# A change to a kernel

A Trainium2 kernel in raw Bass. Each change is traced through the code before it is run; then its result is given, and at the end why.

## The inputs

From the reference program:

~~~python
kernel_name = 'mk_seq_postln_d4_jaxref_r8_f6d7b0'
~~~

The reference program's inputs, by name, type and shape:

~~~text
L0_attn_X: float32 [8, 512, 128]
L0_attn_W_in: float32 [128, 384]
L0_attn_b_in: float32 [384]
L0_attn_W_out: float32 [128, 128]
L0_attn_b_out: float32 [128]
L0_attn_gamma: float32 [128]
L0_attn_beta: float32 [128]
L0_ffn_gate_w: float32 [8, 128]
L0_ffn_expert_bias: float32 [8]
L0_ffn_w1: float32 [8, 128, 352]
L0_ffn_w2: float32 [8, 352, 128]
L0_ffn_w3: float32 [8, 128, 352]
L1_attn_W_attn: float32 [128, 384]
L1_attn_b_attn: float32 [384]
L1_attn_W_proj: float32 [128, 128]
L1_attn_b_proj: float32 [128]
L1_attn_temperature: float32 [1]
L1_ffn_w1_w: float32 [512, 128]
L1_ffn_w1_s: float32 [512]
L1_ffn_w2_w: float32 [512, 128]
L1_ffn_w2_s: float32 [512]
L1_ffn_h1_w: float32 [512, 512]
L1_ffn_h1_s: float32 [512]
L1_ffn_h2_w: float32 [512, 512]
L1_ffn_h2_s: float32 [512]
L1_ffn_w3_w: float32 [128, 512]
L1_ffn_w3_s: float32 [128]
L2_attn_wq: float32 [128, 128]
L2_attn_wk: float32 [128, 128]
L2_attn_wv: float32 [128, 128]
L2_ffn_router: float32 [128, 8]
L2_ffn_experts_gate: float32 [8, 128, 64]
L2_ffn_experts_up: float32 [8, 128, 64]
L2_ffn_experts_down: float32 [8, 64, 128]
L2_ffn_shared_gate: float32 [128, 128]
L2_ffn_shared_up: float32 [128, 128]
L2_ffn_shared_down: float32 [128, 128]
L3_attn_Wqkv: float32 [128, 384]
L3_attn_Wo: float32 [128, 128]
L3_attn_bo: float32 [128]
L3_ffn_router_w: float32 [8, 128]
L3_ffn_w1: float32 [8, 512, 128]
L3_ffn_b1: float32 [8, 512]
L3_ffn_w2: float32 [8, 128, 512]
L3_ffn_b2: float32 [8, 128]
~~~

## The kernel

This version passes the check below. Parts that the changes do not touch are left out, as marked.

~~~python
import concourse.bass as bass
from concourse import mybir
from contextlib import ExitStack, contextmanager
FP32 = mybir.dt.float32
F32R = mybir.dt.float32r
ACT = mybir.ActivationFunctionType
ALU = mybir.AluOpType
AX = mybir.AxisListType
B, S, D = 8, 512, 128
P = 128
NT = S // P
H, DH = 16, 8
HG = 4
NG = H // HG
NGRP = B * NG
R = 32
EPS = 1e-5
SHIFT = 3 * DH
def within(index, count):
    return not isinstance(index, int) or 0 <= index < count
@contextmanager
def cleared(nc, semaphores):
    yield
    with nc.Block() as block:
        @block.sync
        def _(sp):
# ... lines 27 to 35 left out
    nc.vector.tensor_scalar(var_eps[:, :], mean_var[:, :, 1], EPS, None, ALU.add).then_inc(ready, 1)
def attention_phase(nc, name, x_sb, dram, const, rope, causal, alibi, pre_norm, residual, prefetch):
    ctx, used = ExitStack(), []
    with ctx:
        def sb(label, shape, dt=FP32):
            return ctx.enter_context(nc.sbuf_tensor(f"{name}_{label}", shape, dt))
        def sem(label):
            used.append(ctx.enter_context(nc.semaphore(f"{name}_{label}")))
# ... lines 44 to 50 stand in the diff
        exp_scale = 1.0 if alibi else DH ** -0.5
        w_qkv = sb("w_qkv", [P, 3 * D])
        w_out = sb("w_out", [P, D])
        b_out = sb("b_out", [P, D])
        b_qkv = sb("b_qkv", [P, 3 * D]) if has_bias else None
        tables = sb("tables", [P, 2, NT, D]) if rope else None
        q_scale = sb("q_scale", [P, 1]) if alibi else None
        gamma = sb("gamma", [P, 2]) if pre_norm else None
        x_in = sb("x_in", [P, NT, D])
# ... lines 60 to 66 left out
        bias_cols = sb("bias_cols", [P, NG * NT * HG * 2]) if alibi else None
        v_stage = sb("v_stage", [P, 2, NT, D])
        v_heads = sb("v_heads", [P, NT, H, R])
        q_cat = [sb(f"q_cat{i}", [P, NT, HG, R]) for i in range(NCAT)]
        k_cat = [sb(f"k_cat{i}", [P, NT, HG, R]) for i in range(NCAT)]
        k_maskT = [sb(f"k_maskT{i}", [P, HG, S], F32R) for i in range(NG)]
        qT = [sb(f"qT{i}", [P, S], F32R) for i in range(2)]
        q_shiftT = [sb(f"q_shiftT{i}", [P, S], F32R) for i in range(2)]
        probs = [sb(f"probs{i}", [P, HG, PL]) for i in range(2)]
        neg_max = [sb(f"neg_max{i}", [P, NT, HG]) for i in range(2)]
        outT = sb("outT", [P, S])
        r_sum = sb("r_sum", [P, NT, HG])
        heads = sb("heads", [P, NT, D])
        headsT = sb("headsT", [P, S])
        y = sb("y", [P, NT, D])
        stats = sb("stats", [P, NT, 6])
        stats0 = y[:, :, :].rearrange("p t c -> p (t c)")[:, 0:6 * B * NT].rearrange("p (t k) -> p t k", k=6)
        mean_var = sb("mean_var", [P, NT, 2])
        var_eps = sb("var_eps", [P, NT])
        rstd = sb("rstd", [P, NT])
# ... lines 87 to 96 stand in the diff
        columns_set = sem("columns_set")
        x_in_ready = sem("x_in_ready")
        xT_psum, xT_ready = sem("xT_psum"), sem("xT_ready")
        qkv_psum, qkv_ready = sem("qkv_psum"), sem("qkv_ready")
        q_rotated, k_rotated = sem("q_rotated"), sem("k_rotated")
        passed = sem("passed")
        cats_ready = sem("cats_ready")
        v_ready = sem("v_ready")
        kT_psum, kT_ready = sem("kT_psum"), sem("kT_ready")
        qT_psum, qT_ready = sem("qT_psum"), sem("qT_ready")
        s1_psum, max_done = sem("s1_psum"), sem("max_done")
        shift_ready = sem("shift_ready")
        qs_psum, qs_ready = sem("qs_psum"), sem("qs_ready")
        st_psum, exp_done = sem("st_psum"), sem("exp_done")
        acc_psum, outT_ready = sem("acc_psum"), sem("outT_ready")
        out_psum, heads_ready = sem("out_psum"), sem("heads_ready")
        hT_psum, hT_ready = sem("hT_psum"), sem("hT_ready")
        y_psum, y_ready = sem("y_psum"), sem("y_ready")
        var_ready, rstd_ready = sem("var_ready"), sem("rstd_ready")
        ctx.enter_context(cleared(nc, used))
# ... lines 117 to 125 stand in the diff
            at = UNITS * g + q - LAG
            return at // UNITS, at % UNITS // NT, at % NT
        @block.sync
        def _(sp):
            tiles = {"w_qkv": w_qkv, "w_out": w_out, "b_out": b_out, "b_qkv": b_qkv,
                     "gamma": gamma, "q_scale": q_scale, "bias_cols": bias_cols}
            for key in dram["loads"]:
                sp.dma_start(tiles[key][:, :], dram[key]).then_inc(loaded, 16)
# ... lines 134 to 139 left out
        def run(engine, body):
            body(0)
            body(1)
            with engine.Fori(2, B) as b:
                body(b)
            body(B)
            body(B + 1)
# ... lines 147 to 176 stand in the diff
                            if q == 0:
                                pe.wait_ge(kT_ready, G + 1)
                                pe.wait_ge(qT_ready, G + 1)
                            if later(n, 2):
                                pe.wait_ge(max_done, n - 1)
                            k_len = P * (t + 1) if causal else S
                            m = nc.tensor.matmul(s1[t % 2][:, 0:k_len], qT[g % 2][:, t * P:(t + 1) * P],
                                                 k_maskT[g][:, j, 0:k_len], start=True, stop=not causal)
                            if causal:
                                m = nc.tensor.matmul(s1[t % 2][:, t * P:k_len], ident_r[:, :], mask_qk[:, :],
                                                     start=False, stop=True)
# ... lines 188 to 203 stand in the diff
                                m = nc.tensor.matmul(bank[:, 0:P], ident_r[:, :], mask_kq[:, :], start=False, stop=True)
                            m.then_inc(st_psum, 1)
                        if q in V_AT and within(G - 2, NGRP):
# ... lines 207 to 216 stand in the diff
                                m = nc.tensor.matmul(
                                    acc[R * j:R * j + R, S - lens[kt]:S], v_heads[:, kt, (g - 2) % NG * HG + j, :],
                                    probs[g % 2][:, j, offs[kt]:offs[kt] + lens[kt]],
                                    start=(kt == 0), stop=(kt == NT - 1), tile_position=(0, R * j))
                            if kt == NT - 1:
# ... lines 222 to 253 stand in the diff
            act.wait_ge(loaded, ALL_LOADED)
            def body(b):
                g0 = (b - 1) * NG
# ... lines 257 to 263 stand in the diff
                            nc.scalar.activation(q_shiftT[(g - 1) % 2][:, :], misc[:, :], ACT.Copy).then_inc(qs_ready, 1)
                        hg, j, kt = second_pass(g, q)
                        GU = g0 + hg
                        if within(GU, NGRP):
                            n = GU * UNITS + NT * j + kt
                            act.wait_ge(st_psum, n + 1)
# ... lines 270 to 298 stand in the diff
                            if pre_norm:
                                nc.scalar.activation(xT[:, :], misc[:, :], ACT.Identity, bias=gamma[:, 1:2],
# ... lines 301 to 307 stand in the diff
                            nc.scalar.activation(headsT[:, :], misc[:, :], ACT.Copy).then_inc(hT_ready, 1)
            run(act, body)
        @block.gpsimd
        def _(pool):
            pool.wait_ge(loaded, ALL_LOADED)
            if pre_norm:
                pool.wait_ge(stats0_ready, 1)
# ... lines 315 to 323 left out
            def stack(b, g):
                G = b * NG + g
                q, k = (qk_rot[:, n, :, g * HG * DH:(g + 1) * HG * DH].rearrange("p t (j d) -> p t j d", j=HG)
                        for n in range(2))
                qc, kc = q_cat[g % NCAT], k_cat[g % NCAT]
# ... lines 329 to 331 left out
                if later(G, NCAT):
                    pool_wait(qs_psum, G - NCAT + 1)
# ... lines 334 to 340 left out
            def rotate_keys(b):
                pool_wait(qkv_ready, (b + 1) * NT)
# ... lines 343 to 348 left out
            def place_v(b, slot):
                if later(b, 1):
                    pool_wait(acc_psum, b * NG)
# ... lines 352 to 370 left out
        def _(dve):
            V = nc.vector
            for c in q_cat + k_cat:
                V.memset(c[:, :, :, :], 0.0)
            dve.drain()
            for c in q_cat:
                V.memset(c[:, :, :, SHIFT + 2:SHIFT + 4], 1.0)
            for c in k_cat:
# ... lines 379 to 381 left out
            if alibi:
                cols = bias_cols[:, :].rearrange("p (g t j r) -> p g t j r", g=NG, t=NT, j=HG)
                for g in range(NG):
                    V.tensor_copy(k_cat[g][:, :, :, SHIFT + 2:SHIFT + 4], cols[:, g])
                    V.tensor_scalar(q_cat[g][:, :, :, SHIFT + 4:SHIFT + 6], cols[:, g], -1.0, None, ALU.mult)
# ... lines 387 to 400 left out
            def rows_in(b):
                if later(b, 1):
                    dve.wait_ge(xT_psum, b)
                if not pre_norm:
                    V.tensor_copy(x_in[:, :, :], x_sb[:, bass.ts(b, NT), :]).then_inc(x_in_ready, 1)
                    return
                for t in range(NT):
                    tt = b * NT + t
                    m = V.tensor_scalar(x_in[:, t, :], x_sb[:, tt, :], norm0[:, tt, 0:1], rstd0[:, tt, :],
                                        ALU.subtract, ALU.mult)
                m.then_inc(x_in_ready, 1)
            def take_qkv(b, t):
                dve.wait_ge(qkv_psum, b * NT + t + 1)
                if t == 0 and later(b, 1):
                    dve.wait_ge(k_rotated, b)
                if t == 0 and later(b, 2):
                    dve.wait_ge(v_ready, b - 1)
                v_dst = v_stage[:, b % 2, t, :]
                if has_bias:
                    V.tensor_tensor(qk[:, t, :, :], misc[:, 0:2 * D], b_qkv[:, 0:2 * D], ALU.add)
                    V.tensor_tensor(v_dst, misc[:, 2 * D:3 * D], b_qkv[:, 2 * D:3 * D], ALU.add).then_inc(qkv_ready, 1)
                else:
                    V.tensor_copy(qk[:, t, :, :], misc[:, 0:2 * D])
                    V.tensor_copy(v_dst, misc[:, 2 * D:3 * D]).then_inc(qkv_ready, 1)
            def rotate_queries(b, piece):
                if piece == 0:
                    if later(b, 1):
                        dve.wait_ge(cats_ready, b * NG)
                    dve.wait_ge(qkv_ready, (b + 1) * NT)
                    if rope:
                        V.tensor_tensor(qk_rot[:, 0, :, :], qk[:, :, 0, :], tables[:, 0, :, :], ALU.mult)
                    else:
                        V.tensor_scalar(qk_rot[:, 0, :, :], qk[:, :, 0, :], q_scale[:, 0:1], None,
                                        ALU.mult).then_inc(q_rotated, 1)
                elif rope and piece < 3:
                    o = piece - 1
                    V.tensor_tensor(q_tmp[:, :, o::2], qk[:, :, 0, 1 - o::2], tables[:, 1, :, o::2], ALU.mult)
                elif rope:
                    dve.drain()
                    V.tensor_tensor(qk_rot[:, 0, :, :], qk_rot[:, 0, :, :], q_tmp[:, :, :], ALU.add).then_inc(q_rotated, 1)
                elif piece == 1:
                    V.tensor_copy(qk_rot[:, 1, :, :], qk[:, :, 1, :]).then_inc(k_rotated, 1)
            def heads_out(b, g, G):
# ... lines 444 to 450 stand in the diff
                V.tensor_tensor(
                    heads[:, :, hg * HG * DH:(hg + 1) * HG * DH].rearrange("p t (j d) -> p t j d", j=HG),
                    slots[:, :, :, 0:DH], r_sum[:, :, :].unsqueeze(3).to_broadcast([P, NT, HG, DH]),
                    ALU.mult).then_inc(heads_ready, 1)
            def add_and_norm(a, step):
                if step == 0:
                    dve.wait_ge(y_psum, a + 1)
                    V.scalar_tensor_tensor(y[:, :, :], x_sb[:, bass.ts(a, NT), :], residual, misc_t, ALU.mult,
                                           ALU.add).then_inc(y_ready, 1)
                if step == 1:
                    dve.drain()
                    V.tensor_tensor(y[:, :, :], y[:, :, :], b_out[:, :].unsqueeze(1).to_broadcast([P, NT, D]), ALU.add)
                if step in (2, 3):
                    if step == 2:
                        dve.drain()
                    for t in (2 * step - 4, 2 * step - 3):
                        V.bn_stats(stats[:, t, :], y[:, t, :])
                if step == 4:
                    dve.drain()
                    for t in range(NT):
                        V.bn_aggr(mean_var[:, t, :], stats[:, t, :])
                if step == 5:
                    dve.drain()
                    V.tensor_scalar(var_eps[:, :], mean_var[:, :, 1], EPS, None, ALU.add).then_inc(var_ready, 1)
            def body(b):
                g0 = (b - 1) * NG
                for g in range(NG):
                    G = g0 + g
                    for q in range(UNITS):
                        if (g, q) == (0, 1) and within(b, B):
                            rows_in(b)
                        if within(G, NGRP):
                            j, t = q // NT, q % NT
                            V_in = s1[t % 2][:, 0:P * (t + 1) if causal else S]
                            dve.wait_ge(s1_psum, G * UNITS + q + 1)
                            V.tensor_reduce(neg_max[g % 2][:, t, j:j + 1], V_in, AX.X, ALU.max,
                                            negate=True).then_inc(max_done, 1)
                            if q == UNITS - 1:
                                dve.drain()
                                qc = q_cat[g % NCAT]
                                V.tensor_copy(qc[:, :, :, SHIFT].bitcast(F32R), neg_max[g % 2][:, :, :])
                                dve.drain()
                                V.tensor_tensor(qc[:, :, :, SHIFT + 1], neg_max[g % 2][:, :, :], qc[:, :, :, SHIFT],
                                                ALU.subtract).then_inc(shift_ready, 1)
                        if q == 2 and within(G - 3, NGRP):
# ... lines 496 to 507 stand in the diff
                                            rstd[:, t:t + 1], ALU.subtract, ALU.mult)
            run(dve, body)
            dve.drain()
E8, TOP = 8, 2
HID0 = 352
KT0 = [128, 128, 96]
HT3 = 4
# ... lines 515 to 559 left out
def experts_phase(nc, kind, x_sb, weights, const, I, loaded_now):
    ctx, used = ExitStack(), []
    with ctx:
        def sb(label, shape, dt=FP32):
            return ctx.enter_context(nc.sbuf_tensor(f"{kind}_{label}", shape, dt))
        def pb(label, shape=(P, S)):
            return ctx.enter_context(nc.psum_tensor(f"{kind}_{label}", list(shape), FP32))
        def sem(label):
            used.append(ctx.enter_context(nc.semaphore(f"{kind}_{label}")))
# ... lines 569 to 571 left out
        ident, neg_half = const["ident"], const["neg_half"]
        router, rank = sb("router", [P, E8]), sb("rank", [P, NT * E8])
        small = [(router, f"{kind}_router"), (rank, "rank_rows")]
        if m0:
# ... lines 576 to 582 left out
            UNITS, STEPS = E8 * len(KT0), E8
            x_scaled = [sb(f"x_scaled{i}", [P, NT, D]) for i in range(2)]
            xeT = [sb(f"xeT{i}", [P, S]) for i in range(2)]
            outT = sb("outT", [P, S])
            hid = [sb(f"hid{i}", [P, S]) for i in range(len(KT0))]
            xe_bank, accT = pb("xe_bank"), pb("accT")
        if m2:
# ... lines 590 to 592 left out
            UNITS = STEPS = E8 // 2 + 1
            hid = [sb(f"hid{i}", [P, S]) for i in range(UNITS)]
# ... lines 595 to 597 left out
        if m3:
# ... lines 599 to 602 left out
            UNITS, STEPS = E8 * HT3, E8 + 1
            hid = [[sb(f"hid{i}_{j}", [P, S]) for j in range(HT3)] for i in range(2)]
            hid_bank = [pb(f"hid_bank{i}") for i in range(4)]
            out_banks = [pb(f"out_bank{i}") for i in range(2)]
            acc = sb("acc", [P, NT, D])
# ... lines 608 to 610 left out
        misc = pb("misc")
        misc_t = misc[:, :].rearrange("p (t c) -> p t c", t=NT)
        logits = misc[:, 0:NT * E8].rearrange("p (t e) -> p t e", t=NT)
        x_in, xT_new, xT = sb("x_in", [P, NT, D]), sb("xT_new", [P, S]), sb("xT", [P, S])
# ... lines 615 to 623 left out
        x_in_ready, xT_psum, xT_new_ready = sem("x_in_ready"), sem("xT_psum"), sem("xT_new_ready")
# ... lines 625 to 631 left out
        acc_psum, outT_ready = sem("acc_psum"), sem("outT_ready")
# ... lines 633 to 636 left out
        ctx.enter_context(cleared(nc, used))
        block = ctx.enter_context(nc.Block())
# ... lines 639 to 642 left out
        def _(sp):
# ... lines 644 to 647 left out
        def some(index, count):
            return within(index, count)
        @block.tensor
        def _(pe):
            pe.wait_ge(loaded, ALL_LOADED)
            last = [None]
            def take_misc():
                if last[0] is not None:
                    pe.wait_ge(*last[0])
            def transposes(views_, full, done):
                take_misc()
                for t in range(NT):
                    m = nc.tensor.transpose(views_[t][0], views_[t][1], ident[:, :])
                m.then_inc(full, 1)
                last[0] = done
            def front(c, s):
                if s == 1 and some(c, B):
                    pe.wait_ge(x_in_ready, c + 1)
                    transposes([(misc_t[:, t, :], x_in[:, t, :]) for t in range(NT)], xT_psum, (xT_new_ready, c + 1))
                if s == 2 and some(c, B):
                    take_misc()
# ... lines 669 to 672 left out
                    last[0] = (logits_read, c + 1)
            def coefficients_down(m):
                pe.wait_ge(now_ready, m + 1)
                transposes([(misc[0:E8, t * P:(t + 1) * P], coef_now[:, t, :]) for t in range(NT)],
                           coefT_psum, (coefT_ready, m + 1))
            def products_m0(m, k, E):
                e, ht = k // 3, k % 3
                n = m * UNITS + k
# ... lines 681 to 684 left out
                for w, bank in ((w1, g_bank), (w3, u_bank)):
                    last_mm = nc.tensor.matmul(bank[k % 2][0:KT0[ht], :], w[:, e, ht * P:ht * P + KT0[ht]],
                                               xeT[e % 2][:, :], start=True, stop=True)
                last_mm.then_inc(hid_psum, 1)
            def second_m0(m, k):
                e, ht = k // 3, k % 3
                pe.wait_ge(hid_ready, m * UNITS + k + 1)
                if k == 0 and (not isinstance(m, int) or m >= 1):
                    pe.wait_ge(outT_ready, m)
                mm = nc.tensor.matmul(accT[:, :], w2[0:KT0[ht], e, ht, :], hid[ht][0:KT0[ht], :],
                                      start=(k == 0), stop=(k == UNITS - 1))
                mm.then_inc(hid_used, 1)
            def body_m0(c):
                m = c - 1
                if not isinstance(c, int):
                    last[0] = (logits_read, c)
                for s in range(STEPS):
                    E = m * E8 + s
                    for ht in range(3):
# ... lines 704 to 706 left out
                        if ht == 1 and some(E + 1, B * E8):
# ... lines 708 to 710 left out
                            for t in range(NT):
                                mm = nc.tensor.transpose(xe_bank[:, t * P:(t + 1) * P], x_scaled[(s + 1) % 2][:, t, :],
                                                         ident[:, :])
# ... lines 714 to 716 left out
                    if s == 1 and some(c - 2, B):
                        pe.wait_ge(outT_ready, c - 1)
                        transposes([(misc_t[:, t, :], outT[:, t * P:(t + 1) * P]) for t in range(NT)],
                                   y_psum, (y_read, c - 1))
                    front(c, s)
                if some(m, B):
                    second_m0(m, UNITS - 1)
            def body_m2(c):
                m = c - 1
                if not isinstance(c, int):
                    last[0] = (logits_read, c)
                def second(k):
                    pe.wait_ge(hid_ready, m * UNITS + k + 1)
                    if k == 0 and (not isinstance(m, int) or m >= 1):
                        pe.wait_ge(outT_ready, m)
                    mm = nc.tensor.matmul(out_bank[:, :], down[:, k, :], hid[k][:, :], start=(k == 0), stop=(k == UNITS - 1))
# ... lines 733 to 735 left out
                for s in range(STEPS):
                    n = m * UNITS + s
                    if some(m, B):
                        if not isinstance(n, int) or n >= 2:
                            pe.wait_ge(hid_ready, n if s == 0 else n - 1)
                        for w, bank in ((gate, g_bank), (up, u_bank)):
                            mm = nc.tensor.matmul(bank[s % 2][:, :], w[:, s, :], xT[:, :], start=True, stop=True)
# ... lines 743 to 753 left out
                    if s == 1 and some(c - 2, B):
                        pe.wait_ge(outT_ready, c - 1)
                        transposes([(misc_t[:, t, :], y_T[:, t * P:(t + 1) * P]) for t in range(NT)],
                                   y_psum, (y_read, c - 1))
                    front(c, s)
                if some(m, B):
                    second(UNITS - 1)
            def body_m3(c):
                m = c - 1
                if not isinstance(c, int):
                    last[0] = (logits_read, c)
                if some(m, B):
                    coefficients_down(m)
                for s in range(STEPS):
                    for i in range(HT3):
                        k = HT3 * s + i
                        if s < E8 and some(m, B):
                            n = m * UNITS + k
# ... lines 772 to 775 left out
                        if s >= 1 and some(m, B):
                            e, E = s - 1, m * E8 + s - 1
                            if i == 0:
                                pe.wait_ge(act_done, m * UNITS + HT3 * s)
                                if not isinstance(E, int) or E >= 2:
                                    pe.wait_ge(out_read, E - 1)
                            for kt in range(HT3):
                                mm = nc.tensor.matmul(out_banks[e % 2][:, i * D:(i + 1) * D],
                                                      hid[e % 2][kt][:, i * P:(i + 1) * P], w2[:, e, kt, :],
                                                      start=(kt == 0), stop=(kt == HT3 - 1))
                            if i == NT - 1:
                                mm.then_inc(hid_used, 1)
                    if s == 0 and some(m, B):
                        take_misc()
                        for t in range(NT):
                            mm = nc.tensor.matmul(misc_t[:, t, :], coefT[:, t * P:(t + 1) * P], b2[:, :],
                                                  start=True, stop=True)
                        mm.then_inc(base_psum, 1)
                        last[0] = (base_read, m + 1)
# ... lines 795 to 803 left out
        def _(act):
            act.wait_ge(loaded, ALL_LOADED)
            def front(c, s):
                if s == 1 and some(c, B):
                    act.wait_ge(xT_psum, c + 1)
                    if not m0 and (not isinstance(c, int) or c >= 1):
                        act.wait_ge(now_ready, c)
                    nc.scalar.activation(xT_new[:, :], misc[:, :], ACT.Copy).then_inc(xT_new_ready, 1)
                if s == 3 and some(c, B):
                    act.wait_ge(logits_read, c + 1)
                    nc.scalar.activation(prob[:, :, :], prob[:, :, :], ACT.Exp).then_inc(exp_ready, 1)
            def body(c):
                m = c - 1
                if not m0 and some(m, B):
                    act.wait_ge(coefT_psum, m + 1)
                    nc.scalar.activation(coefT[:, :], misc[0:E8, :], ACT.Copy).then_inc(coefT_ready, 1)
                for s in range(STEPS):
                    if m0:
                        E = m * E8 + s
                        for ht in range(3):
                            k = 3 * s + ht
                            n = m * UNITS + k
                            if k == 1 and some(c - 2, B):
                                act.wait_ge(acc_done, UNITS * (c - 1))
                                if not isinstance(c, int) or c - 2 >= 1:
                                    act.wait_ge(y_psum, c - 2)
                                nc.scalar.activation(outT[:, :], accT[:, :], ACT.Copy).then_inc(outT_ready, 1)
# ... lines 831 to 836 left out
                            if ht == 1 and some(E + 1, B * E8):
# ... lines 838 to 840 left out
                                nc.scalar.activation(xeT[(s + 1) % 2][:, :], xe_bank[:, :], ACT.Copy).then_inc(xeT_ready, 1)
                    if m2:
                        n = m * UNITS + s
                        if s == 0 and some(c - 2, B):
                            act.wait_ge(acc_done, UNITS * (c - 1))
                            if not isinstance(c, int) or c - 2 >= 1:
                                act.wait_ge(y_psum, c - 2)
                            nc.scalar.activation(y_T[:, :], out_bank[:, :], ACT.Copy).then_inc(outT_ready, 1)
# ... lines 849 to 853 left out
                        if s < E8 // 2 and some(m, B):
                            v = m * (E8 // 2) + s
                            act.wait_ge(c_psum, v + 1)
                            if not isinstance(v, int) or v >= 1:
                                act.wait_ge(hid_ready, m * UNITS + s)
                            nc.scalar.activation(c_rows[:, :], c_bank[:, :], ACT.Copy).then_inc(c_read, 1)
                    if m3 and s < E8:
                        for i in range(HT3):
                            k = HT3 * s + i
                            n = m * UNITS + k
# ... lines 864 to 879 left out
        def _(pool):
# ... lines 881 to 886 left out
        def _(dve):
# ... lines 888 to 890 left out
            def route(c):
# ... lines 892 to 905 left out
                for chosen in (best, second):
# ... lines 907 to 916 left out
                    if chosen is best:
# ... lines 918 to 944 left out
            def rows_in(c):
                if some(c, B):
                    if not isinstance(c, int) or c >= 1:
                        dve.wait_ge(xT_psum, c)
                    nc.vector.tensor_copy(x_in[:, :, :], x_sb[:, bass.ts(c, NT), :]).then_inc(x_in_ready, 1)
# ... lines 950 to 957 left out
            def tail(c, s):
                if s == 1 and some(c - 2, B):
                    x_rows = x_sb[:, bass.ts(c - 2, NT), :]
                    if not m3:
                        dve.wait_ge(y_psum, c - 1)
                        nc.vector.tensor_tensor(y[:, :, :], misc_t, x_rows, ALU.add).then_inc(y_read, 1)
# ... lines 964 to 971 left out
            def body(c):
                m = c - 1
                if not m0 and some(m, B):
                    dve.wait_ge(xT_new_ready, m + 1)
                    if not isinstance(m, int) or m >= 1:
                        dve.wait_ge(hid_psum, m * UNITS)
# ... lines 978 to 980 left out
                if m3:
                    if some(c - 2, B):
                        dve.drain()
                        nc.vector.tensor_copy(y[:, :, :], acc[:, :, :])
                        dve.drain()
                for s in range(STEPS):
                    if s == 0:
                        rows_in(c)
                    if m0:
                        E = m * E8 + s
                        for ht in range(3):
                            k = 3 * s + ht
                            n = m * UNITS + k
# ... lines 994 to 1001 left out
                    if m2 and some(m, B):
                        n = m * UNITS + s
# ... lines 1004 to 1015 left out
                    if m3 and some(m, B):
                        if s == 0:
                            dve.wait_ge(base_psum, m + 1)
                            nc.vector.tensor_tensor(acc[:, :, :], misc_t, x_sb[:, bass.ts(m, NT), :],
                                                    ALU.add).then_inc(base_read, 1)
                        else:
                            dve.drain()
                            dve.wait_ge(hid_used, m * E8 + s)
                            for t in range(NT):
                                mm = nc.vector.scalar_tensor_tensor(
                                    acc[:, t, :], out_banks[(s - 1) % 2][:, t * D:(t + 1) * D],
                                    coef[:, m * NT + t, s - 1:s], acc[:, t, :], ALU.mult, ALU.add)
# ... lines 1028 to 1036 left out
def ffn1_phase(nc, x_sb, weights, const, I, loaded_now):
    ctx, used = ExitStack(), []
    with ctx:
        def sb(label, shape, dt=FP32):
            return ctx.enter_context(nc.sbuf_tensor(f"f1_{label}", shape, dt))
        def sem(label):
            used.append(ctx.enter_context(nc.semaphore(f"f1_{label}")))
# ... lines 1044 to 1050 left out
        ident, neg_half = const["ident"], const["neg_half"]
        x_in, xT = sb("x_in", [P, NT, D]), sb("xT", [P, S])
# ... lines 1053 to 1057 left out
        banks = [ctx.enter_context(nc.psum_tensor(f"f1_bank{i}", [P, S], FP32)) for i in range(6)]
        misc = ctx.enter_context(nc.psum_tensor("f1_misc", [P, S], FP32))
        out_bank = ctx.enter_context(nc.psum_tensor("f1_out_bank", [P, S], FP32))
        out_t = out_bank[:, :].rearrange("p (t c) -> p t c", t=NT)
        loaded = sem("loaded")
        x_in_ready, xT_psum, xT_ready = sem("x_in_ready"), sem("xT_psum"), sem("xT_ready")
# ... lines 1064 to 1068 left out
        ctx.enter_context(cleared(nc, used))
        block = ctx.enter_context(nc.Block())
# ... lines 1071 to 1073 left out
        def _(sp):
# ... lines 1075 to 1077 left out
        def _(pe):
            pe.wait_ge(loaded, ALL_LOADED)
            def transpose_x(c):
                pe.wait_ge(x_in_ready, c + 1)
                for t in range(NT):
                    m = nc.tensor.transpose(misc[:, t * P:(t + 1) * P], x_in[:, t, :], ident[:, :])
                m.then_inc(xT_psum, 1)
            def first(c):
                pe.wait_ge(xT_ready, c + 1)
                for o in range(HT1):
# ... lines 1088 to 1090 left out
                    for w, bank in ((w1, 0), (w2, 1)):
                        m = nc.tensor.matmul(banks[2 * (o % 2) + bank][:, :], w[:, o * P:(o + 1) * P], xT[:, :],
# ... lines 1093 to 1130 left out
        def _(act):
            act.wait_ge(loaded, ALL_LOADED)
            def copy_xT(c):
                act.wait_ge(xT_psum, c + 1)
                if not isinstance(c, int) or c >= 1:
                    act.wait_ge(gu_psum, c * HT1)
                nc.scalar.activation(xT[:, :], misc[:, :], ACT.Copy).then_inc(xT_ready, 1)
# ... lines 1138 to 1166 left out
        def _(pool):
# ... lines 1168 to 1171 left out
        def _(dve):
            dve.wait_ge(loaded, ALL_LOADED)
            def rows_in(c):
                if not isinstance(c, int) or c >= 1:
                    dve.wait_ge(xT_psum, c)
                nc.vector.tensor_copy(x_in[:, :, :], x_sb[:, bass.ts(c, NT), :]).then_inc(x_in_ready, 1)
# ... lines 1178 to 1211 left out
def attention2_phase(nc, x_sb, const, I, prefetch):
    ctx, used = ExitStack(), []
    with ctx:
        def sb(label, shape, dt=FP32):
            return ctx.enter_context(nc.sbuf_tensor(f"a2_{label}", shape, dt))
        def pb(label):
            return ctx.enter_context(nc.psum_tensor(f"a2_{label}", [P, S], FP32))
        def sem(label):
            used.append(ctx.enter_context(nc.semaphore(f"a2_{label}")))
            return used[-1]
        ident, ident_r, mask_qk, neg_half = (const[k] for k in ("ident", "ident_r", "mask_qk", "neg_half"))
        SCALE = D ** -0.5
        w_qkv, tables = sb("w_qkv", [P, 3 * D]), sb("tables", [P, 2, NT, D])
        x_in, xT = sb("x_in", [P, NT, D]), sb("xT", [P, S])
        qk, qk_rot, qk_tmp = sb("qk", [P, NT, 2, D]), sb("qk_rot", [P, 2, NT, D]), sb("qk_tmp", [P, NT, D])
        v = sb("v", [P, 2, NT, D])
        qT, kT = sb("qT", [P, S]), sb("kT", [P, S])
# ... lines 1229 to 1235 left out
        misc, out_bank = pb("misc"), pb("out_bank")
        loaded, prefetched = sem("loaded"), sem("prefetched")
        x_in_ready, xT_psum, xT_ready = sem("x_in_ready"), sem("xT_psum"), sem("xT_ready")
        qkv_psum, qkv_ready, rotated = sem("qkv_psum"), sem("qkv_ready"), sem("rotated")
        qT_psum, qT_ready, kT_psum, kT_ready = sem("qT_psum"), sem("qT_ready"), sem("kT_psum"), sem("kT_ready")
# ... lines 1241 to 1244 left out
        ctx.enter_context(cleared(nc, used))
        block = ctx.enter_context(nc.Block())
        ALL_LOADED = 32
        @block.sync
        def _(sp):
# ... lines 1250 to 1263 left out
        def _(pe):
            pe.wait_ge(loaded, ALL_LOADED)
            def body(b):
                a = b - 1
                for s in range(6):
                    if s == 0 and within(b, B):
                        pe.wait_ge(x_in_ready, b + 1)
                        if not isinstance(b, int) or b >= 1:
                            pe.wait_ge(kT_ready, b)
                        for t in range(NT):
                            m = nc.tensor.transpose(misc[:, t * P:(t + 1) * P], x_in[:, t, :], ident[:, :])
                        m.then_inc(xT_psum, 1)
                    if s < NT and within(a, B):
                        n = a * NT + s
                        if s == 0:
                            pe.wait_ge(qT_ready, a + 1)
                            pe.wait_ge(kT_ready, a + 1)
# ... lines 1281 to 1286 left out
                    if s in (1, 2) and within(b, B):
                        for t in (2 * s - 2, 2 * s - 1):
                            n = b * NT + t
                            if t == 0:
                                pe.wait_ge(xT_ready, b + 1)
                            if not isinstance(n, int) or n >= 2:
                                pe.wait_ge(qkv_ready, n - 1)
# ... lines 1294 to 1314 left out
                    if s == 5 and within(b, B):
                        pe.wait_ge(rotated, b + 1)
                        for n, (full, done) in enumerate(((qT_psum, xT_ready), (kT_psum, qT_ready))):
                            pe.wait_ge(done, b + 1)
                            for t in range(NT):
                                m = nc.tensor.transpose(misc[:, t * P:(t + 1) * P], qk_rot[:, n, t, :], ident[:, :])
                            m.then_inc(full, 1)
            phase(pe, body)
        @block.scalar
        def _(act):
            act.wait_ge(loaded, ALL_LOADED)
            def body(b):
                a = b - 1
                for s in range(6):
                    if s == 0 and within(b, B):
                        act.wait_ge(xT_psum, b + 1)
                        if not isinstance(b, int) or b >= 1:
                            act.wait_ge(qkv_psum, b * NT)
                        nc.scalar.activation(xT[:, :], misc[:, :], ACT.Copy).then_inc(xT_ready, 1)
# ... lines 1334 to 1343 left out
                    if s in (1, 2) and within(b, B):
                        for t in (2 * s - 2, 2 * s - 1):
# ... lines 1346 to 1351 left out
                            nc.scalar.activation(v[:, b % 2, t, :], qkv_bank[t % 2][:, 2 * D:3 * D],
                                                 ACT.Copy).then_inc(qkv_ready, 1)
                    if 1 <= s <= NT and within(a, B):
# ... lines 1355 to 1358 left out
                        nc.scalar.activation(probsT[t % 2][:, 0:(t + 1) * P], pT_bank[t % 2][:, 0:(t + 1) * P],
                                             ACT.Copy).then_inc(pT_ready, 1)
                    if s == 5 and within(b, B):
                        for dst, full, done in ((qT, qT_psum, qT_ready), (kT, kT_psum, kT_ready)):
                            act.wait_ge(full, b + 1)
                            if not isinstance(b, int) or b >= 1:
                                act.wait_ge(s_psum, b * NT)
                            nc.scalar.activation(dst[:, :], misc[:, :], ACT.Copy).then_inc(done, 1)
            phase(act, body)
        @block.gpsimd
        def _(pool):
# ... lines 1370 to 1373 left out
        def _(dve):
            dve.wait_ge(loaded, ALL_LOADED)
            def body(b):
                a, V = b - 1, nc.vector
                for s in range(6):
                    if s == 0 and within(b, B):
                        if not isinstance(b, int) or b >= 1:
                            dve.wait_ge(xT_psum, b)
                        V.tensor_copy(x_in[:, :, :], x_sb[:, bass.ts(b, NT), :]).then_inc(x_in_ready, 1)
# ... lines 1383 to 1404 left out
                    if s == 3 and within(b, B):
                        dve.wait_ge(qkv_ready, (b + 1) * NT)
                        if not isinstance(b, int) or b >= 1:
                            dve.wait_ge(kT_psum, b)
# ... lines 1409 to 1471 left out
def program(nc, I, out, stages):
    ctx = ExitStack()
    with ctx:
        def sb(label, shape, dt=FP32):
            return ctx.enter_context(nc.sbuf_tensor(label, shape, dt))
# ... lines 1477 to 1484 left out
        loaded = ctx.enter_context(nc.semaphore("x_loaded"))
        converted = ctx.enter_context(nc.semaphore("consts_converted"))
        stored = ctx.enter_context(nc.semaphore("stored"))
        x_rows = I["x"].rearrange("(t p) c -> p t c", p=P)
        with nc.Block() as block:
            @block.sync
            def _(sp):
# ... lines 1492 to 1496 left out
            def _(dve):
# ... lines 1498 to 1503 left out
        def heads(name, loads, rope, alibi, **how):
# ... lines 1505 to 1530 left out
        with nc.Block() as block:
            @block.sync
            def _(sp):
# ... lines 1534 to 1548 left out
~~~

## The check

Each version is built for the chip and then run in the instruction-level simulator with its race detector on. The run must end, and the outputs must be finite and agree with the reference within bounds. A version can fail by a data race, a semaphore race, a deadlock, NaN or inf, wrong values, a read of memory that it has not written, or a refusal by the build. The simulator fills memory that was never written with NaN and refuses most reads of bytes that still belong to an earlier tile.

## Change 1, to the kernel above

~~~diff
--- before.py
+++ after.py
@@ -44,7 +44,6 @@
             return used[-1]
         has_bias = "b_qkv" in dram
         NCAT = NG
-        STR = NT
         lens = [S - P * kt if causal else S for kt in range(NT)]
         offs = [sum(lens[:kt]) for kt in range(NT)]
         PL = sum(lens)
@@ -87,10 +86,10 @@
         ident, head_mask, ident_r, mask_qk, mask_kq, neg_half = (
             const[k] for k in ("ident", "head_mask", "ident_r", "mask_qk", "mask_kq", "neg_half"))
         s1 = [ctx.enter_context(nc.psum_tensor(f"{name}_s1_{i}", [P, S], FP32)) for i in range(2)]
-        st = [ctx.enter_context(nc.psum_tensor(f"{name}_st_{i}", [P, S], FP32)) for i in range(STR)]
+        st = [ctx.enter_context(nc.psum_tensor(f"{name}_st_{i}", [P, S], FP32)) for i in range(3)]
         acc = ctx.enter_context(nc.psum_tensor(f"{name}_acc", [P, S], FP32))
-        misc = ctx.enter_context(nc.psum_tensor(f"{name}_misc", [P, S], FP32))
-        misc_t, acc_t = (m[:, :].rearrange("p (t c) -> p t c", t=NT) for m in (misc, acc))
+        turn, misc = (ctx.enter_context(nc.psum_tensor(f"{name}_{n}", [P, S], FP32)) for n in ("turn", "misc"))
+        turn_t, misc_t = (m[:, :].rearrange("p (t c) -> p t c", t=NT) for m in (turn, misc))
         loaded = sem("loaded")
         prefetched = sem("prefetched")
         stats0_ready, norm0_ready = sem("stats0_ready"), sem("norm0_ready")
@@ -117,9 +116,14 @@
         block = ctx.enter_context(nc.Block())
         ALL_LOADED = 16 * (len(dram["loads"]) + (1 if rope else 0))
         UNITS = HG * NT
-        LAG = UNITS + 4
-        V_AT = (9, 11, 12, 14)
-        QKV_AT = ((0, 12), (0, 14), (1, 9), (1, 11))
+        LAG = UNITS + 5
+        BODY = NG * UNITS
+        ST_BANK = [p % 3 for p in range(BODY - 1)] + [1]
+        K_AT = (4, 5, 7, 9)
+        V_AT = (8, 10, 12, 14)
+        QKV_AT = ((0, 9), (0, 12), (0, 15), (1, 7))
+        def bank_since(p):
+            return next(d for d in range(1, BODY) if ST_BANK[p - d] == ST_BANK[p])
         def later(index, first):
             return not isinstance(index, int) or index >= first
         def second_pass(g, q):
@@ -147,30 +151,29 @@
         @block.tensor
         def _(pe):
             pe.wait_ge(loaded, ALL_LOADED)
-            last = [None]
-            def take_misc():
-                if last[0] is not None:
-                    pe.wait_ge(*last[0])
-            def transposes(tiles, full, bank=misc_t):
+            last = {"turn": None, "misc": None}
+            def take(bank):
+                if last[bank] is not None:
+                    pe.wait_ge(*last[bank])
+            def transposes(bank, tiles, full, done):
+                take(bank)
                 for t in range(NT):
-                    m = nc.tensor.transpose(bank[:, t, :], tiles[t], ident[:, :])
+                    m = nc.tensor.transpose((turn_t if bank == "turn" else misc_t)[:, t, :], tiles[t], ident[:, :])
                 m.then_inc(full, 1)
-            def through_misc(tiles, full, done):
-                take_misc()
-                transposes(tiles, full)
-                last[0] = done
+                last[bank] = done
             def stacked(cat):
                 return [cat[:, t, :, :].rearrange("p j r -> p (j r)") for t in range(NT)]
             def body(b):
                 g0 = (b - 1) * NG
                 if not isinstance(b, int):
-                    last[0] = (qT_ready, g0 + 1)
+                    last.update(turn=(qT_ready, g0 + 1), misc=(qs_ready, g0 - 1))
                 for g in range(NG):
                     G = g0 + g
                     for q in range(UNITS):
                         if q == 1 and within(G - 3, NGRP):
                             pe.wait_ge(outT_ready, G - 2)
-                            transposes([outT[:, t * P:(t + 1) * P] for t in range(NT)], out_psum, acc_t)
+                            transposes("turn", [outT[:, t * P:(t + 1) * P] for t in range(NT)], out_psum,
+                                       (heads_ready, G - 2))
                         if within(G, NGRP):
                             j, t = q // NT, q % NT
                             n = G * UNITS + q
@@ -188,16 +191,17 @@
                             m.then_inc(s1_psum, 1)
                         if q == 2 and within(G - 1, NGRP):
                             pe.wait_ge(shift_ready, G)
-                            through_misc(stacked(q_cat[(g - 1) % NCAT]), qs_psum, (qs_ready, G))
+                            transposes("misc", stacked(q_cat[(g - 1) % NCAT]), qs_psum, (qs_ready, G))
                         hg, j, kt = second_pass(g, q)
                         GU = g0 + hg
                         if within(GU, NGRP):
                             n = GU * UNITS + NT * j + kt
                             if j == 0 and kt == 0:
                                 pe.wait_ge(qs_ready, GU + 1)
-                            bank = st[kt % STR]
-                            if later(n, STR):
-                                pe.wait_ge(exp_done, n - STR + 1)
+                            p = UNITS * g + q
+                            bank = st[ST_BANK[p]]
+                            if later(n, bank_since(p)):
+                                pe.wait_ge(exp_done, n - bank_since(p) + 1)
                             m = nc.tensor.matmul(bank[:, 0:lens[kt]], k_maskT[hg % NG][:, j, kt * P:(kt + 1) * P],
                                                  q_shiftT[hg % 2][:, S - lens[kt]:S], start=True, stop=not causal)
                             if causal:
@@ -207,10 +211,8 @@
                             kt = V_AT.index(q)
                             pe.wait_ge(exp_done, (G - 1) * UNITS - NT + kt + 1)
                             if kt == 0:
-                                if within(G + 1, NGRP):
-                                    pe.wait_ge(kT_ready, G + 2)
-                                else:
-                                    pe.wait_ge(heads_ready, G - 2)
+                                if later(G, 3):
+                                    pe.wait_ge(outT_ready, G - 2)
                                 if g == 2:
                                     pe.wait_ge(v_ready, b)
                             for j in range(HG):
@@ -222,32 +224,30 @@
                                 m.then_inc(acc_psum, 1)
                         if q == 4 and within(G + 1, NGRP):
                             pe.wait_ge(cats_ready, G + 2)
-                            if later(G, 3):
-                                pe.wait_ge(heads_ready, G - 2)
-                            transposes(stacked(k_cat[(g + 1) % NCAT]), kT_psum, acc_t)
-                        if q == 7 and within(G + 1, NGRP):
-                            through_misc(stacked(q_cat[(g + 1) % NCAT]), qT_psum, (qT_ready, G + 2))
-                        if (g, q) == (0, 10) and within(b, B):
+                            transposes("turn", stacked(k_cat[(g + 1) % NCAT]), kT_psum, (kT_ready, G + 2))
+                        if q == 12 and within(G + 1, NGRP):
+                            transposes("turn", stacked(q_cat[(g + 1) % NCAT]), qT_psum, (qT_ready, G + 2))
+                        if (g, q) == (0, 6) and within(b, B):
                             pe.wait_ge(x_in_ready, b + 1)
-                            through_misc([x_in[:, t, :] for t in range(NT)], xT_psum, (xT_ready, b + 1))
+                            transposes("misc", [x_in[:, t, :] for t in range(NT)], xT_psum, (xT_ready, b + 1))
                         if (g, q) in QKV_AT and within(b, B):
                             t = QKV_AT.index((g, q))
                             if t == 0:
                                 pe.wait_ge(xT_ready, b + 1)
-                            take_misc()
+                            take("misc")
                             nc.tensor.matmul(misc[:, 0:3 * D], xT[:, t * P:(t + 1) * P], w_qkv[:, :],
                                              start=True, stop=True).then_inc(qkv_psum, 1)
-                            last[0] = (qkv_ready, b * NT + t + 1)
+                            last["misc"] = (qkv_ready, b * NT + t + 1)
+                        if (g, q) == (2, 6) and within(b - 2, B):
+                            pe.wait_ge(heads_ready, NG * (b - 1))
+                            transposes("misc", [heads[:, t, :] for t in range(NT)], hT_psum, (hT_ready, b - 1))
                         if (g, q) == (2, 9) and within(b - 2, B):
-                            pe.wait_ge(heads_ready, NG * (b - 1))
-                            through_misc([heads[:, t, :] for t in range(NT)], hT_psum, (hT_ready, b - 1))
-                        if (g, q) == (2, 12) and within(b - 2, B):
-                            take_misc()
+                            take("misc")
                             for t in range(NT):
                                 m = nc.tensor.matmul(misc_t[:, t, :], headsT[:, t * P:(t + 1) * P], w_out[:, :],
                                                      start=True, stop=True)
                             m.then_inc(y_psum, 1)
-                            last[0] = (y_ready, b - 1)
+                            last["misc"] = (y_ready, b - 1)
             run(pe, body)
         @block.scalar
         def _(act):
@@ -257,7 +257,7 @@
                 for g in range(NG):
                     G = g0 + g
                     for q in range(UNITS):
-                        if q == 3 and within(G - 1, NGRP):
+                        if q == 2 and within(G - 1, NGRP):
                             act.wait_ge(qs_psum, G)
                             if later(G, 3):
                                 act.wait_ge(st_psum, UNITS * (G - 2))
@@ -270,29 +270,29 @@
                             if j == 0 and kt == 0 and later(GU, 2):
                                 act.wait_ge(acc_psum, GU - 1)
                             nc.scalar.activation(probs[hg % 2][:, j, offs[kt]:offs[kt] + lens[kt]],
-                                                 st[kt % STR][:, 0:lens[kt]], ACT.Exp,
+                                                 st[ST_BANK[UNITS * g + q]][:, 0:lens[kt]], ACT.Exp,
                                                  scale=exp_scale).then_inc(exp_done, 1)
-                        if q in (5, 6, 7, 8) and within(G + 1, NGRP):
-                            j = q - 5
+                        if q in K_AT and within(G + 1, NGRP):
+                            j = K_AT.index(q)
                             if j == 0:
                                 act.wait_ge(kT_psum, G + 2)
                                 if later(G, NG - 1):
                                     act.wait_ge(st_psum, UNITS * (G - 2))
-                            m = nc.scalar.activation(k_maskT[(g + 1) % NG][:, j, :], acc[:, :], ACT.Copy,
+                            m = nc.scalar.activation(k_maskT[(g + 1) % NG][:, j, :], turn[:, :], ACT.Copy,
                                                      scale=head_mask[:, j:j + 1])
                             if j == HG - 1:
                                 m.then_inc(kT_ready, 1)
-                        if q == 9 and within(G + 1, NGRP):
+                        if q == 12 and within(G + 1, NGRP):
                             act.wait_ge(qT_psum, G + 2)
                             if later(G, 1):
                                 act.wait_ge(s1_psum, UNITS * G)
-                            nc.scalar.activation(qT[(g + 1) % 2][:, :], misc[:, :], ACT.Copy).then_inc(qT_ready, 1)
+                            nc.scalar.activation(qT[(g + 1) % 2][:, :], turn[:, :], ACT.Copy).then_inc(qT_ready, 1)
                         if q == 15 and within(G - 2, NGRP):
                             act.wait_ge(acc_psum, G - 1)
                             if later(G, 3):
                                 act.wait_ge(out_psum, G - 2)
                             nc.scalar.activation(outT[:, :], acc[:, :], ACT.Copy).then_inc(outT_ready, 1)
-                        if (g, q) == (0, 11) and within(b, B):
+                        if (g, q) == (0, 7) and within(b, B):
                             act.wait_ge(xT_psum, b + 1)
                             if later(b, 1):
                                 act.wait_ge(qkv_psum, b * NT)
@@ -301,7 +301,7 @@
                                                      scale=gamma[:, 0:1]).then_inc(xT_ready, 1)
                             else:
                                 nc.scalar.activation(xT[:, :], misc[:, :], ACT.Copy).then_inc(xT_ready, 1)
-                        if (g, q) == (2, 10) and within(b - 2, B):
+                        if (g, q) == (2, 7) and within(b - 2, B):
                             act.wait_ge(hT_psum, b - 1)
                             if later(b, 3):
                                 act.wait_ge(y_psum, b - 2)
@@ -444,7 +444,7 @@
                 dve.wait_ge(out_psum, G - 2)
                 if g == 3 and later(b, 2):
                     dve.wait_ge(hT_psum, b - 1)
-                slots = acc_t.rearrange("p t (j r) -> p t j r", j=HG)
+                slots = turn_t.rearrange("p t (j r) -> p t j r", j=HG)
                 V.reciprocal(r_sum[:, :, :], slots[:, :, :, DH])
                 dve.drain()
                 hg = (g - 3) % NG
@@ -496,12 +496,12 @@
                             heads_out(b, g, G)
                         if (g, q - 1) in QKV_AT and within(b, B):
                             take_qkv(b, QKV_AT.index((g, q - 1)))
-                        if g == 1 and q >= 12 and within(b, B):
-                            rotate_queries(b, q - 12)
+                        if g == 1 and 9 <= q < 13 and within(b, B):
+                            rotate_queries(b, q - 9)
                         if within(b - 2, B):
-                            add_and_norm(b - 2, UNITS * (g - 2) + q - 13)
-                        if g == 3 and q in (6, 8, 10, 12) and within(b - 2, B):
-                            t = q // 2 - 3
+                            add_and_norm(b - 2, UNITS * (g - 2) + q - 10)
+                        if g == 3 and q in (4, 6, 8, 10) and within(b - 2, B):
+                            t = q // 2 - 2
                             if t == 0:
                                 dve.wait_ge(rstd_ready, b - 1)
                             V.tensor_scalar(x_sb[:, (b - 2) * NT + t, :], y[:, t, :], mean_var[:, t, 0:1],
~~~

### Trace

1. The diff, hunk by hunk.
 - `STR` is dropped.
 - PSUM: `st` goes from 4 banks to 3. A new bank `turn` joins `misc` and `acc`, and `acc_t` becomes `turn_t`.
 - Constants: `LAG` goes from 20 to 21; `BODY`, `ST_BANK`, `K_AT` and `bank_since` are new; `V_AT` and `QKV_AT` get new positions.
 - PE: `last` becomes one entry per bank. The `out`, `kT` and `qT` transposes go through `turn`; `qs`, `xT`, qkv, `hT` and `y` go through `misc`. The `st` waits use `bank_since`. The first V matmul waits on `outT_ready`. The positions (0,6), (2,6), (2,9) and q == 12 are new.
 - ACT: the `qs` copy moves to q == 2, the K copies to `K_AT`, the `qT` copy to q == 12, the `xT` copy to (0,7) and the `headsT` copy to (2,7).
 - DVE: `heads_out` reads `turn_t`. `rotate_queries` starts at (1,9), `add_and_norm` at (2,10), and the final rows at (3,4). The line that places `take_qkv` is unchanged context.

2. PSUM space. Two `s1`, three `st`, `acc`, `turn` and `misc` make 8 banks of [P, 512] fp32, 2 KiB each. The Trainium skill's PSUM page gives 8 banks per partition, so they fit exactly.

3. `ST_BANK` at the wrap. `[p % 3 for p in range(63)] + [1]` gives p = 61: 1, 62: 2, 63: 1, then 0: 0, 1: 1, 2: 2.
 - `bank_since(0)` tries 63 (1), 62 (2), 61 (1), 60 (0) and returns 4. Negative indices wrap as intended.
 - `bank_since(1)` = 2, `bank_since(2)` = 4, `bank_since(63)` = 2, and the middle ones are 3.
 - The wait `exp_done >= n - d + 1` means that unit n - d has been read. ACT picks its bank by `ST_BANK[UNITS * g + q]`, the same p. The first unit n = 0 falls at p = 21 of body 1, and units 0 to 2 have no earlier user. This rotation holds.

4. Second-pass timing. With lag 21, group G - 1 starts at q = 5 of unit G and waits `qs_ready >= GU + 1` = G. PE transposes `q_cat` for that group at q = 2, and ACT copies at q = 2 before its exp of q = 2. PE's q = 2 transposes come before its q = 2 `st` matmul, so ACT's wait on `qs_psum` is met without its own later exp.
 The V matmuls need units (G-2)*16 + 12 + kt, issued at q = 1..4. V runs at 8, 10, 12, 14 with the wait `(G - 1) * UNITS - NT + kt + 1`, which is exactly that unit's count.

5. Is `turn` safe between its three users?
 - q = 1: the `out` transposes take `(qT_ready, G + 1)`, and q = 0 has already waited for that value.
 - q = 4: the `k` transposes take `(heads_ready, G - 2)`, which DVE posts after `heads_out`.
 - q = 12: the `q` transposes take `(kT_ready, G + 2)`, raised by the K copy at q = 9.
 Each rewrite follows its reader's increment. `acc` is now used only by V and the `outT` copy, and `outT_ready >= G - 2` before the first V matmul orders the bank's reuse.

6. Loop entry for `last`. In a traced body, `turn=(qT_ready, g0 + 1)` matches the previous unit's G + 2, and `misc=(qs_ready, g0 - 1)` matches (3,2) of the body before. After the loop, body(B) meets a value built from the loop's b. For b = 7 that is `qs_ready` 27, already waited for at (3,5). The register's value after the loop is not printed, and nothing further is claimed.

7. The `misc` chain and its drainers. PE issues qkv piece t at `QKV_AT[t]`: (0,9), (0,12), (0,15), (1,7). DVE drains with
 `if (g, q - 1) in QKV_AT and within(b, B):` then `take_qkv(b, QKV_AT.index((g, q - 1)))`.
 So DVE needs a step (g, q) one past each entry, with q in `range(UNITS)` = 0..15.
 - (0,9): DVE (0,10), t = 0.
 - (0,12): DVE (0,13), t = 1.
 - (0,15): DVE would need (0,16), which does not exist. At (1,0) the key is (1,-1), which is not in the tuple.
 - (1,7): DVE (1,8), t = 3.
 Question: does anything else take piece 2? The printed callers of `take_qkv` show only this line, and `rotate_queries` only waits. The old tuple ended its g = 0 entries at 14, giving DVE (0,15), so it never met the edge.

8. Follow body(0) by hand. g0 = -4, so G runs -4..-1 and no s1, st, V, out or qs work lies within range in units 0 and 1.
 - DVE (0,1): `rows_in(0)`, `x_in_ready` = 1.
 - PE (0,6): transposes x, `xT_psum` = 1. ACT (0,7): `xT_ready` = 1.
 - PE (0,9): waits `xT_ready` 1, writes misc, `qkv_psum` = 1, and sets last misc to `(qkv_ready, 1)`.
 - DVE (0,10): takes t = 0, `qkv_ready` = 1.
 - PE (0,12): passes at 1, `qkv_psum` = 2, next wait 2. DVE (0,13): `qkv_ready` = 2.
 - PE (0,15): passes at 2, `qkv_psum` = 3, last misc `(qkv_ready, 3)`.
 - DVE goes on to (1,8), t = 3: `dve.wait_ge(qkv_psum, b * NT + t + 1)` asks for 4.
 - PE (1,2): the qs transposes are outside range, so `last["misc"]` stays. PE (1,7): `take("misc")` waits `qkv_ready >= 3`, while it stands at 2.
 PE waits for a third `qkv_ready`; DVE, its only printed source, waits for a fourth `qkv_psum`, which PE posts only after that wait. Neither can move. The rotation at DVE (1,9) also asks for `qkv_ready` 4, but is not reached.

9. Remaining places. `hT` at (2,6) waits `heads_ready` 4(b-1), which `heads_out` at (2,2) supplies. `y` at (2,9) waits `hT_ready`, and DVE reads it at (2,10), which exists. Steps 1 to 5 fall on (2,11) to (2,15), and the `rstd` wait comes at (3,4). Most of the Pool body is left out, so its order is not judged; it does not bear on step 8, since no Pool wait stands between the two stuck engines.

10. Weighing. The slot rotation, the `turn` handoffs and the lag close on printed lines. The entry (0,15) in `QKV_AT` has no DVE step after it within its group, so piece 2 is never taken. The stall comes in the first body, at PE (1,7), on every schedule, and before any attention arithmetic that could show wrong values. The forecast is a hang.

Verdict before the run: it deadlocks (chance of passing: 2 in 100).

### Result

The version deadlocked.

~~~text
DeadlockException: Deadlock detected!
simulate(): machine quiescent with 38 timeline(s) still parked — deadlock:
  core 0 I-106: parked on SemWait { wait: SyncWait { sync_type: semaphore, id: 112, ant_name: Some("a0_qkv_ready"), wait_mode: sem_ge_imm, wait_value: Some(3), wait_reg: None }, receive_overhead_ns: 29 }
  core 0 I-1735: parked on SemWait { wait: SyncWait { sync_type: semaphore, id: 118, ant_name: Some("a0_kT_psum"), wait_mode: sem_ge_imm, wait_value: Some(1), wait_reg: None }, receive_overhead_ns: 8 }
[cut]
~~~

## Trying a fix

Step 7 found the fault: the entry (0, 15) in QKV_AT has no DVE step after it. The message's I-106, parked on a0_qkv_ready at 3, is step 8's PE wait in take("misc") at (1, 7). I-1735's wait for a0_kT_psum at 1 fits ACT's K copy at (3, 4), downstream of it. The message is cut.

~~~diff
--- before.py
+++ after.py
@@ -122,5 +122,5 @@
         K_AT = (4, 5, 7, 9)
         V_AT = (8, 10, 12, 14)
-        QKV_AT = ((0, 9), (0, 12), (0, 15), (1, 7))
+        QKV_AT = ((0, 9), (0, 12), (0, 14), (1, 7))
         def bank_since(p):
             return next(d for d in range(1, BODY) if ST_BANK[p - d] == ST_BANK[p])
~~~

PE writes piece 2 at (0, 14), after DVE has taken piece 1 at (0, 13), and DVE takes it at (0, 15). That raises qkv_ready to 3 before (1, 2) or (1, 7) asks for it. No bank or count changes. The risk is a hidden second fault: rotate_queries now waits cats_ready at (1, 9), and the Pool order behind that wait is left out. A pass is likely. Chance of passing: 83 in 100.

The patched version passed the check.

The run confirms that with (0, 14) every piece has a DVE step, and that the `cats_ready` wait at (1, 9), where the try could not judge the left-out Pool lines, does not stall. The patch cures the fault: it adds no wait and gives up only the position (0, 15), which leaves one step fewer between pieces 1 and 2. The patched version was not run on a chip.

## Why change 1 failed

The deciding rule comes from the code: a position in `QKV_AT` whose successor leaves `range(UNITS)` has no consumer, because DVE tests `(g, q - 1)` inside one group. The unchanged DVE line was safe in the earlier kernel because its g = 0 entries were 12 and 14, and its others (1,9) and (1,11). A chip would hang too (not run), since the program itself lacks the increment.

The trace in hindsight. Steps 7 and 8 hold and decided the case. Step 1 is wrong in one detail: it lists PE's position (2,9) as new, but the diff keeps that line, which held the `hT` transposes before; only its use for `y` is new. The printed part of the message does not show DVE's wait for `qkv_psum` 4; that half rests on the code. Step 9 left the Pool body unjudged because its lines are mostly left out, and step 6 left open the loop value after the loop. The patched version's pass supports the `turn` handoffs, the bank rotation and that loop entry in the simulator only, as the patch leaves them alone; the failing run reached none of them.

To carry over. When a change moves producer positions in a schedule whose consumer tests position minus one inside the same group, check every entry for a consumer step, especially one on the last position of a group.
